# A change to a kernel

A Trainium2 kernel in raw Bass. Each change is traced through the code before it is run; then its result is given, and at the end why.

## The inputs

The reference program's inputs, by name, type and shape:

~~~text
x: float32 [6250, 256]
src: int32 [200000]
dst: int32 [200000]
L0_gnn_W: float32 [3, 256, 256]
L0_gnn_al: float32 [3, 8, 32]
L0_gnn_ar: float32 [3, 8, 32]
L0_gnn_b: float32 [3, 256]
L0_mix_Wq: float32 [256, 256]
L0_mix_Wkv: float32 [512, 256]
L0_mix_Wproj: float32 [256, 256]
L0_mix_bproj: float32 [256]
L0_ffn_gamma: float32 [256]
L0_ffn_beta: float32 [256]
L0_ffn_Wr: float32 [256, 8]
L0_ffn_br: float32 [8]
L0_ffn_W1: float32 [8, 256, 512]
L0_ffn_b1: float32 [8, 512]
L0_ffn_W2: float32 [8, 512, 256]
L0_ffn_b2: float32 [8, 256]
~~~

## The kernel

This version passes the check below. Parts that the changes do not touch are left out, as marked.

~~~python
import numpy as np
import concourse.bass as bass
from concourse import mybir
from contextlib import ExitStack
F32 = mybir.dt.float32
BF16 = mybir.dt.bfloat16
I32 = mybir.dt.int32
U32 = mybir.dt.uint32
U16 = mybir.dt.uint16
ALU = mybir.AluOpType
ACT = mybir.ActivationFunctionType
AX = mybir.AxisListType
P = 128
# ... lines 14 to 19 left out
NT = -(-N // P)
NP = NT * P
CH = 4
SLOT = CH * P
RING = 4
LISTS = 2 * RING
BATCH = 4
LEAST = 5
CTL = 11
BLK = P + P // D
THIRD = 21846
CELL = 64
SHIFT = (SLOT // CELL).bit_length() - 1
CELLS = 32
EP = CELLS * CELL * P
# ... lines 35 to 40 stand in the diff
ROW = MSG + 2 * H
UV = 2 * H
PARTS = 3
EXPERTS = 8
HID = 512
HB = HID // P
SLOPE = 0.2
# ... lines 48 to 77 left out
def build(nc, a, out):
    es = ExitStack()
    with es:
        def sb(name, shape, dt=F32):
            return es.enter_context(nc.sbuf_tensor(name, shape, dt))
        def sem(name):
            return es.enter_context(nc.semaphore(name))
        table = [nc.dram_tensor(f"table{l}", (NP, ROW), F32).ap() for l in range(LAYERS)]
# ... lines 86 to 93 stand in the diff
        ones = kc[:, K_ONE:K_ONE + P]
        node = kc[:, K_NODE:K_PREV]
        base, valid = kc[:, K_BASE:K_VALID], kc[:, K_VALID:K_CELL]
        res = sb("res", [P, NT, C])
        wext = sb("wext", [P, LAYERS, 2, EXT])
        b_bc = sb("b_bc", [P, LAYERS, C])
        bproj = sb("bproj", [P, C])
# ... lines 101 to 112 left out
        meta = sb("meta", [P, LISTS, CH, 2], I32)
        dstb = sb("dstb", [P, LISTS, SLOT], U16)
        iota_t = sb("iota_t", [P, P])
        gat = sb("gat", [P, RING, CH, ROW])
        dl = sb("dl", [P, CH])
        sel = sb("sel", [P, CH, P])
        selT = sb("selT", [P, SLOT], BF16)
        lg2 = sb("lg2", [P, CH, UV])
        lg = sb("lg", [P, CH, H])
        msg = sb("msg", [P, 2, CH, MSG])
        zb = sb("zb", [P, MSG], BF16)
        ctl = sb("ctl", [1, NT, CTL], I32)
        small = sb("small", [P, 256])
        ismall = sb("ismall", [P, 64], I32)
# ... lines 127 to 130 left out
        xn = sb("xn", [P, 2, C])
        xT = sb("xT", [P, 2, 2, P])
        hrow = sb("hrow", [P, 2, ROW])
        rec = sb("rec", [P, H])
        region = sb("region", [P, 3584])
        dcell = region[:, 0:CELLS * CELL].bitcast(I32).rearrange("p (a b) -> p a b", b=CELL)
        albc = region[:, 2048:2048 + LAYERS * C].rearrange("p (l c) -> p l c", c=C)
# ... lines 138 to 145 stand in the diff
        second = msg[:, 1, :, :].rearrange("p c m -> p (c m)")
        mv = second[:, 0:2 * NT].rearrange("p (t w) -> p t w", w=2)
        rstd = second[:, 2 * NT:3 * NT]
        seg = msg[:, 0, :, :].rearrange("p c m -> p (c m)")[:, 0:H * P].rearrange("p (h n) -> p h n", h=H)
        uv = region[:, 256:256 + NT * UV].rearrange("p (t w) -> p t w", w=UV)
        neg = region[:, 256:768]
        epos = region[:, 768:1280]
# ... lines 153 to 163 left out
        mi8 = region[:, 1830:1838].bitcast(U32)
        def by_head(x):
            return x.rearrange("p (h d) -> p h d", h=H)
        bank = [es.enter_context(nc.psum_tensor(f"bank{i}", [P, 512], F32)) for i in range(8)]
        acc = bank[0]
        uv_p = bank[2]
        y_psum = (bank[1], bank[7])
# ... lines 171 to 185 stand in the diff
        xT_out = [sem("xT_out0"), sem("xT_out1")]
        h_done, hp_free = ([sem(f"{n}{l}") for l in range(LAYERS)] for n in ("h_done", "hp_free"))
        row_out = [[sem(f"row_out{l}_{b}") for b in range(1 if l else 2)] for l in range(LAYERS)]
        (meta_in, list_ready, gathered, selT_ready, uv_ready, logit_ready, ex_ready,
         slot_done, tile_first, tile_last, agg_done, acc_free) = (
            [sem(f"{n}{l}") for l in range(LAYERS)] for n in (
                "meta_in", "list_ready", "gathered",
                "selT_ready", "uv_ready", "logit_ready", "ex_ready", "slot_done", "tile_first", "tile_last",
                "agg_done", "acc_free"))
        xo_ready, xoT_psum, xoT_ready = (
# ... lines 196 to 203 stand in the diff
            sem, ("xnT_in", "mix_psum", "exp_ready", "kq_ready", "mix_free", "q_out",
                  "ctx_done", "ctx_ready"))
        qT_in, at_psum, at_ready, atT_psum, ats_ready, o_psum, o_free = map(
            sem, ("qT_in", "at_psum", "at_ready", "atT_psum", "ats_ready", "o_psum", "o_free"))
        f_var, f_std = sem("f_var"), sem("f_std")
        f_xn, f_tp, f_xT, f_lg, f_d, f_t, f_w, f_wT_p, f_wT, f_h, f_g, f_y, f_yd, f_acc = map(
            sem, ("f_xn", "f_tp", "f_xT", "f_lg", "f_d", "f_t", "f_w", "f_wT_p", "f_wT", "f_h", "f_g",
                  "f_y", "f_yd", "f_acc"))
        f_out = sem("f_out")
# ... lines 213 to 216 left out
        def tile_slots(eng, T, columns=(3, 9)):
            row = ctl[0:1, bass.ds(T, 1), columns[0]:columns[1]].rearrange("a b c -> a (b c)")
            _, values = nc.values_load_multi_w_load_instructions(row, engines=[eng.engine], min_val=0, max_val=TOTAL_MAX)
            return values
        def tile_loads(eng, T):
            row = ctl[0:1, bass.ds(T, 1), 0:5].rearrange("a b c -> a (b c)")
            _, values = nc.values_load_multi_w_load_instructions(row, engines=[eng.engine], min_val=0, max_val=EP - SLOT)
            return values
        def ring_rounds(eng):
            return eng.value_load(ctl[0:1, 0:1, 10:11].rearrange("a b c -> a (b c)"), min_val=NT // LISTS, max_val=TOTAL_MAX // LISTS)
        def exact_asked(eng, l):
            eng.wait_ge(ctl_in, 16)
            eng.wait_ge(span_ready, l + 1)
            return eng.value_load(span_flag, min_val=0, max_val=1)
        @block.sync
        def _(sp):
            sp.dma_start(dcell, a["dst"].rearrange("(p a b) -> p a b", p=P, b=CELL)).then_inc(d_in, 16)
            sp.dma_start(kc[:], a["consts"]).then_inc(k_in, 16)
            for l in range(LAYERS):
                sp.dma_start(wext[:, l, :, 0:C], a["W"][l].rearrange("(k p) c -> p k c", p=P)).then_inc(w_in, 16)
            sp.dma_start(albc, a["al"].rearrange("(a l) c -> a l c", a=1).to_broadcast([P, LAYERS, C])).then_inc(w_in, 16)
            sp.dma_start(arbc, a["ar"].rearrange("(a l) c -> a l c", a=1).to_broadcast([P, LAYERS, C])).then_inc(w_in, 16)
            sp.dma_start(res[:], a["x"].rearrange("(t p) c -> p t c", p=P)).then_inc(x_in, 16)
            for dst, src in ((b_bc[:], a["b"].rearrange("(a l) c -> a l c", a=1).to_broadcast([P, LAYERS, C])),
# ... lines 241 to 249 left out
                sp.dma_start(dst, src).then_inc(late_in, 16)
            sp.wait_ge(d16_ready, 1)
            sp.dma_start(dst16_d.rearrange("(p e) -> p e", p=P), d16).then_inc(d16_out, 16)
            sp.wait_ge(ctl_ready, 1)
            sp.dma_start(ctl_d, ismall[0:NT, 16:16 + CTL]).then_inc(ctl_out, 16)
            sp.wait_ge(ctl_out, 16)
            sp.dma_start(ctl[:], ctl_d.rearrange("(a t) c -> a t c", a=1)).then_inc(ctl_in, 16)
            def first_store(T, b):
                sp.wait_ge(xT_ready, T + 1)
                sp.dma_start(xnT_d[bass.ds(T, 1), :, :].rearrange("a p c -> (a p) c"),
                             xT[:, b, :, :].rearrange("p a b -> p (a b)")).then_inc(xT_out[b], 16)
                sp.wait_ge(hp_free[0], T + 3)
                sp.dma_start(table[0][bass.ds(T * P, P), :], hrow[:, b, :]).then_inc(row_out[0][b], 16)
            first_store(0, 0)
            with sp.Fori(0, NT // 2) as i:
                first_store(2 * i + 1, 1)
                first_store(2 * i + 2, 0)
            sp.wait_ge(ctl_in, 16)
            sp.wait_ge(d16_out, 16)
            for l in range(LAYERS):
                def edges_of(g, start, first):
                    return nc.s_assert_within(start + (g - first) * SLOT, 0, EP - SLOT,
                                              skip_runtime_bounds_check_because="a tile's slots end inside the padding")
                with sp.If(exact_asked(sp, l) > 0), sp.Fori(0, NT) as T:
# ... lines 274 to 287 stand in the diff
                                 ).then_inc(meta_in[l], 16)
                if l == 0:
                    sp.wait_ge(lists_kept, 1)
                    rounds = ring_rounds(sp)
                sp.wait_ge(slot_done[l], BATCH - 1)
                load_batch(0)
                sp.wait_ge(meta_in[l], 32)
# ... lines 295 to 301 stand in the diff
            sp.wait_ge(f_out, 16 * (NT + 2))
        @block.gpsimd
        def _(pool):
            pool.memset(zb[:], 0.0).then_inc(zeros_ready, 1)
            pool.memset(hrow[:], 1.0).then_inc(zeros_ready, 1)
# ... lines 307 to 328 stand in the diff
                    pool.indirect_dma_start(gat[:, r, c, :], None, table[l],
                                            bass.IndirectOffsetOnAxis(meta[:, m, c, 0:1].bitcast(U32), 0),
                                            bounds_check=NP - 1, oob_is_err=False).then_inc(s_done, 16)
                def announce(r, turn):
                    pool.wait_ge(slot_in[l][r], 16 * CH * turn)
                    pool.sem_inc(gathered[l], 1)
                for b in range(len(row_out[l])):
                    if ROWS[l][b]:
                        pool.wait_ge(row_out[l][b], ROWS[l][b])
                with pool.If(exact_asked(pool, l) > 0), pool.Fori(0, NT) as T:
# ... lines 339 to 345 stand in the diff
                pool.wait_ge(slot_done[l], AHEAD)
                for c in range(CH):
                    gather_row(1, 1, c, slot_in[l][1])
                with pool.Fori(0, rounds) as i:
                    for j in range(LISTS):
# ... lines 351 to 359 stand in the diff
                                announce(before, 2 * i + j // RING + 1)
                announce(1, 2 * rounds + 1)
        @block.scalar
        def _(act):
            def row_copy(T, b, l, turn, psum):
                act.wait_ge(row_out[l][b], 16 * turn)
# ... lines 366 to 368 left out
                act.activation(eler[:, bass.ds(T, 1), :].rearrange("p a c -> p (a c)"), psum[:, C:EXT], ACT.Copy).then_inc(hp_free[l], 1)
# ... lines 370 to 374 left out
            def deviations(T, count, turn):
                act.wait_ge(var_ready, turn)
                act.activation(rstd[:, bass.ds(T, count)], rstd[:, bass.ds(T, count)], ACT.Sqrt).then_inc(std_ready, 1)
            deviations(0, 3, 1)
            def first_copy(T, b, turn):
                act.wait_ge(xT_out[b], 16 * turn)
# ... lines 381 to 388 left out
            with act.Fori(0, NT // 2 - 1) as i:
# ... lines 390 to 398 left out
            def gelu(T, e):
                act.wait_ge(f_h, EXPERTS * T + e + 1)
                for k in range(HB):
                    last = act.activation(gT[:, e % 2, k, :], bank[5 + e % 2][:, k * P:(k + 1) * P], ACT.Gelu,
                                          bias=b1[:, e * HB + k:e * HB + k + 1])
                last.then_inc(f_g, 1)
            def to_features(T):
                act.wait_ge(f_tp, T + 1)
                for c in range(2):
                    act.activation(xT[:, 0, c, :], tp[:, c * P:(c + 1) * P], ACT.Identity,
# ... lines 409 to 415 left out
            def store_tile(T):
                act.wait_ge(f_acc, T + 1)
                act.wait_ge(f_out, 16 * (T + 2))
                act.dma_start(out[bass.ds(T * P, P), :], yacc[:, bass.ds(T % 2, 1), :].rearrange("p a c -> p (a c)")
                              ).then_inc(f_out, 16)
            for l in range(LAYERS):
# ... lines 422 to 433 left out
                def turned(T):
                    act.wait_ge(xoT_psum[l], T + 1)
                    act.activation(xT[:, 0, :, :].rearrange("p a b -> p (a b)"), tp[:, 0:C], ACT.Copy).then_inc(xoT_ready[l], 1)
                def next_rows(T):
                    row_copy(T, 0, l + 1, T + 1, hp)
                    act.drain()
                    act.dma_start(table[l + 1][bass.ds(T * P, P), :], hrow[:, 0, :]).then_inc(row_out[l + 1][0], 16)
                def pairs(T, after):
                    shift, first, end1, end2, last, _ = tile_slots(act, T)
                    n0, n1, n2, n3 = (act.snap(v + shift) for v in (first, end1, end2, last))
                    weigh(n0)
                    after(0)
                    with act.Fori(n0 + 1, n1) as n:
                        weigh(n)
                    after(1)
                    with act.Fori(n1, n2) as n:
                        weigh(n)
                    after(2)
                    with act.Fori(n2, n3) as n:
# ... lines 453 to 456 left out
                def tile(T, previous):
                    def after(part):
                        if part == 1 and previous is not None:
                            turned(previous)
                        if part == 2:
                            if l == 0:
                                act.wait_ge(mix_psum, T + 1)
                                act.wait_ge(mix_free, T + 1)
                                act.activation(vx[:, 0:C], bank[5][:, C:2 * C], ACT.Copy)
                                act.activation(neg[:, 0:C], bank[5][:, 0:C], ACT.Relu, scale=-1.0)
# ... lines 467 to 476 left out
                        if part == 3 and l == 1:
                            act.wait_ge(atT_psum, T + 1)
                            act.activation(ats, bank[7][:, 0:C], ACT.Copy).then_inc(ats_ready, 1)
                        if part == 4 and l == 0:
                            act.wait_ge(kq_ready, T + 1)
                            act.dma_start(qT_d[bass.ds(T, 1), :, :].rearrange("a p c -> (a p) c"), kq[:, C:2 * C]).then_inc(q_out, 16)
# ... lines 483 to 510 left out
                def load_input(T):
                    act.dma_start(xnTs.rearrange("p b n -> p (b n)"),
                                  xnT_d[bass.ds(T, 1), :, :].rearrange("a p c -> (a p) c")).then_inc(xnT_in, 16)
                def load_queries(T):
                    act.dma_start(qTs.rearrange("p b n -> p (b n)"),
                                  qT_d[bass.ds(T, 1), :, :].rearrange("a p c -> (a p) c")).then_inc(qT_in, 16)
# ... lines 517 to 523 left out
                if l + 1 < LAYERS:
                    tile(0, None)
                    with act.Fori(1, NT) as T:
# ... lines 527 to 530 left out
                else:
# ... lines 532 to 538 left out
                    with act.Fori(3, NT) as T:
# ... lines 540 to 548 left out
        def _(dve):
            dve_v = nc.vector
            def res_tile(T):
                return res[:, bass.ds(T, 1), :].rearrange("p a c -> p (a c)")
            dve.wait_ge(k_in, 16)
            dve.wait_ge(d_in, 16)
            lo, hi = small[:, 0:CELLS], small[:, 32:32 + CELLS]
            dve_v.tensor_reduce(lo, dcell, AX.X, ALU.min)
            dve_v.tensor_reduce(hi, dcell, AX.X, ALU.max)
            top = small[:, 64:64 + NT]
# ... lines 559 to 561 left out
            h1 = hit[:, 0:NC].rearrange("p (t c) -> p t c", t=NT)
            h2 = hit[:, NC:2 * NC].rearrange("p (t c) -> p t c", t=NT)
# ... lines 564 to 569 left out
            fl = small[:, 128:128 + 2 * NT].rearrange("p (w t) -> p w t", w=2)
            for w, at in ((0, K_CELL), (1, K_CINV)):
                dve_v.tensor_tensor(h2, h1, kc[:, at:at + CELLS].unsqueeze(1).to_broadcast(cells), ALU.mult)
# ... lines 573 to 577 left out
            lf = small[:, 240:244]
            dve_v.tensor_reduce(lf[0:NT, 0:1], tp[0:NT, 0:P], AX.X, ALU.max)
            dve_v.tensor_reduce(lf[0:NT, 1:2], tp[0:NT, P:2 * P], AX.X, ALU.max)
# ... lines 581 to 588 left out
            dve_v.tensor_scalar(d16.rearrange("p (s c q) -> p s c q", c=CH, q=P),
                                dcell.rearrange("p a b -> p (a b)").rearrange("p (s q c) -> p s c q", c=CH, q=P),
# ... lines 591 to 594 left out
            for at in range(2):
                dve_v.tensor_scalar(ismall[0:NT, 2 + at:3 + at], ismall[0:NT, at:at + 1], SHIFT, None, ALU.logical_shift_right)
            dve.drain()
            span = small[:, 236:256]
            low, high, end, held, rows, share, ring, last = (span[0:NT, at:at + 1] for at in range(8))
# ... lines 600 to 609 left out
            dve_v.tensor_tensor(share, rows, tp[0:NT, 258:259], ALU.is_equal)
# ... lines 611 to 614 left out
            pairs_before, slots_before, slots_all, share_next = (tp[0:NT, at:at + 1] for at in (260, 261, 264, 268))
            dve_v.tensor_tensor(ring, slots_before, share, ALU.subtract)
            dve_v.tensor_scalar(ismall[0:NT, 4:5], slots_all, -1.0, float(LISTS * TOTAL_MAX + 1), ALU.mult, ALU.add)
# ... lines 618 to 634 left out
            dve_v.tensor_scalar(out_ctl[:, 0:1], low, float(SLOT), None, ALU.mult)
# ... lines 636 to 654 left out
            hv = hit[:, 0:LAYERS * 2 * C].rearrange("p (l k c) -> p l k c", l=LAYERS, k=2)
            hr = hit[:, 0:LAYERS * 2 * C].rearrange("p (l h d) -> p l h d", l=LAYERS * 2, h=H)
            wflat = wext[:, :, :, :].rearrange("p l k c -> p (l k) c")
            for src, at in ((albc, C), (arbc, C + UV)):
                for l in range(LAYERS):
                    dve_v.tensor_tensor(hv[:, l], wext[:, l, :, 0:C], src[:, l:l + 1, :].to_broadcast([P, 2, C]), ALU.mult)
                dve.drain()
# ... lines 662 to 668 stand in the diff
            slot_of = small[:, 5:6]
            covers, below = sel[0:NT, 0, :], sel[0:NT, 1, :]
            out_ctl, low = ismall[0:NT, 16:16 + CTL], small[0:NT, 236:237]
            dve_v.tensor_copy(begins, out_ctl[:, 9:10])
            dve_v.tensor_copy(ends, out_ctl[:, 2:3])
            dve_v.tensor_copy(number, out_ctl[:, 4:5])
            dve_v.memset(small[0:NT, 1:2], 1.0)
            dve_v.tensor_copy(slot_of, node[:, 0:1])
            dve.drain()
            dve_v.tensor_tensor(offset, low, number, ALU.subtract)
            dve.drain()
            def find_lists(b, j):
                dve_v.tensor_scalar(below, iota[0:NT, :], begins, None, ALU.is_ge)
                dve.drain()
                dve_v.scalar_tensor_tensor(covers, iota[0:NT, :], ends, below, ALU.is_le, ALU.mult).then_inc(mask_ready, 1)
# ... lines 684 to 702 stand in the diff
                dve.drain()
                for j in range(count):
                    dve_v.bn_aggr(bag[:, j, :], bst[:, j, :])
                dve.drain()
                dve_v.tensor_copy(mv[:, bass.ds(T, count), :], bag[:, 0:count, :])
# ... lines 708 to 714 stand in the diff
                dve.wait_ge(xn_free, T + 1)
                dve_v.tensor_scalar(xn[:, b, :], res_tile(T), mv[:, bass.ds(T, 1), 0:1].rearrange("p a b -> p (a b)"),
                                    rstd[:, bass.ds(T, 1)], ALU.subtract, ALU.mult).then_inc(xn_ready, 1)
            dve.wait_ge(x_in, 16)
            stats(0, 3)
            inverse(0, 3, 1)
            first(0, 0)
            with dve.Fori(0, NT // 2 - 1) as i:
# ... lines 723 to 733 left out
            def largest_two(T):
                lgt, mx, i8 = (rt[:, at:at + 8] for at in (R_LOGIT, R_MAX, R_INDEX))
# ... lines 736 to 756 left out
            def out_tile(T):
                return yacc[:, bass.ds(T % 2, 1), :].rearrange("p a c -> p (a c)")
# ... lines 759 to 789 left out
            def exact_maxima(l):
                dve.sem_inc(seg_free[l], 1)
                with dve.If(exact_asked(dve, l) > 0), dve.Fori(0, NT) as T:
                    shift, first, _, _, last, _ = tile_slots(dve, T)
                    dve_v.memset(seg, LOW)
                    with dve.Fori(first, last + 1) as g:
                        dve.wait_ge(seg_rows[l], 16 * CH * (g + shift))
                        dve_v.tensor_scalar(dl[:], meta[:, 0, :, 1:2].rearrange("p c w -> p (c w)"),
                                            base[:, bass.ds(T, 1)], None, ALU.subtract)
                        dve.drain()
                        for c in range(CH):
                            dve_v.tensor_scalar(sel[:, c, :], iota, dl[:, c:c + 1], LOW, ALU.not_equal, ALU.mult)
                        dve.drain()
                        for c in range(CH):
                            for h in range(H):
                                dve_v.scalar_tensor_tensor(seg[:, h, :], sel[:, c, :], gat[:, 0, c, MSG + h:MSG + h + 1],
# ... lines 806 to 810 left out
                    for b in range(2):
                        dve_v.tensor_reduce(small[:, 96 + b * H // 2:96 + (b + 1) * H // 2],
                                            bank[6 + b][:, :].rearrange("p (h e) -> p h e", h=H // 2), AX.X, ALU.max)
                    dve.drain()
                    dve_v.tensor_copy(uv[:, bass.ds(T, 1), 0:H].rearrange("p a h -> p (a h)"), small[:, 96:96 + H])
                    dve.drain()
            def reference_logits(l):
                ext = eler[:, :, :].rearrange("p t c -> p c t")
                dve_v.tensor_reduce(small[:, 0:H], ext[:, 0:H, :], AX.X, ALU.max)
                dve_v.tensor_reduce(small[:, H:2 * H], ext[:, 0:H, :], AX.X, ALU.min)
                dve.drain()
                dve_v.tensor_scalar(small[:, H:2 * H], small[:, H:2 * H], -1.0, None, ALU.mult)
                dve.drain()
                dve.sem_inc(extremes, 1)
                dve.wait_ge(extremesT, l + 1)
                dve_v.tensor_reduce(small[0:2 * H, 16:17], tp[0:2 * H, 0:P], AX.X, ALU.max)
                dve.drain()
                dve_v.tensor_scalar(small[0:2 * H, 32:48], ident[0:2 * H, 0:2 * H], small[0:2 * H, 16:17], None, ALU.mult)
                dve.drain()
                dve.sem_inc(spread, 1)
                dve.wait_ge(spread_done, l + 1)
                dve_v.tensor_copy(small[:, 64:80], tp[:, 0:2 * H])
                dve.drain()
                dve_v.tensor_tensor(small[:, 80:80 + H], small[:, 64:64 + H], small[:, 64 + H:80], ALU.add)
                dve_v.tensor_copy(uv[:, :, 0:H], small[:, 64:64 + H].unsqueeze(1).to_broadcast([P, NT, H]))
                dve.drain()
                dve_v.tensor_reduce(small[:, 88:89], small[:, 80:80 + H], AX.X, ALU.max)
                dve.drain()
                dve_v.tensor_scalar(span_flag, small[0:1, 88:89], SAFE, None, ALU.is_gt).then_inc(span_ready, 1)
# ... lines 840 to 847 left out
                c = hit[:, 0:NT * H].rearrange("p (t h) -> p t h", h=H)
# ... lines 849 to 856 left out
                rest = hit[:, 1024:1024 + NT * UV].rearrange("p (t c) -> p t c", c=UV)
# ... lines 858 to 861 left out
                dve.drain()
                dve_v.tensor_copy(part[1], rest)
                dve.drain()
                dve_v.tensor_tensor(rest, rest, part[1], ALU.subtract)
                dve.drain()
                dve_v.tensor_copy(part[2], rest).then_inc(uvb_ready, 1)
            dve_v.memset(uvb[:, NT, :, :], 0.0)
            for l in range(LAYERS):
                dve.wait_ge(hp_free[l], NT + (2 if l == 0 else 1))
                reference_logits(l)
                dve.drain()
                dve.sem_inc(slot_done[l], AHEAD)
                dve.sem_inc(selT_ready[l], AHEAD)
                dve.sem_inc(agg_done[l], 1)
                dve.sem_inc(acc_free[l], 1)
                dve.wait_ge(ctl_in, 16)
                if l == 1:
                    dve.sem_inc(o_free, 1)
# ... lines 880 to 882 left out
                def selectT(g, T, done):
                    dve.wait_ge(list_ready[l], g)
                    dve_v.tensor_scalar(selT[:], dstb[:, bass.ds(g % LISTS, 1), :].rearrange("p a e -> p (a e)"),
                                        node[:, bass.ds(T, 1)], None, ALU.is_equal).then_inc(done, 1)
                selectT(1, 0, selT_first)
                def rows_of(g):
                    return gat[:, bass.ds(g % RING, 1), :, :].rearrange("p a c w -> p (a c) w")
                def logits(T, g, n, g_next, T_next, opening=False):
                    dve.wait_ge(uv_ready[l], n)
                    dve_v.tensor_reduce(lg2[:], uv_p[:, 0:CH * PARTS * UV].rearrange("p (c k w) -> p c w k", k=PARTS, w=UV), AX.X, ALU.add)
                    dve.drain()
                    if opening:
                        dve_v.tensor_scalar(iota_t[:], iota, base[:, bass.ds(T, 1)], None, ALU.add)
# ... lines 896 to 900 left out
                def messages(g, n):
                    dve.wait_ge(ex_ready[l], n)
                    dve_v.scalar_tensor_tensor(
                        msg[:, bass.ds(n % 2, 1), :, :].rearrange("p a c (h d) -> p (a c) h d", h=H),
                        ex_p.unsqueeze(3).to_broadcast([P, CH, H, D + 1]), 1.0,
                        rows_of(g)[:, :, 0:MSG].rearrange("p c (h d) -> p c h d", h=H), ALU.min, ALU.mult)
                def select(g, n, done):
                    dve.wait_ge(agg_done[l], n)
                    dve_v.tensor_tensor(sel[:], iota_t[:].unsqueeze(1).to_broadcast([P, CH, P]),
                                        meta[:, bass.ds(g % LISTS, 1), :, 1:2].rearrange("p a c w -> p (a c) w").to_broadcast([P, CH, P]),
# ... lines 911 to 934 left out
                def pairs(T, previous, after):
                    shift, first = tile_slots(dve, T, (3, 5))
                    n_first = dve.snap(first + shift)
# ... lines 938 to 942 left out
                        divide(previous, n_first)
                    select(first, n_first, tile_first[l])
                    if l + 1 == LAYERS:
                        end1, end2, last, g_next, unshared = tile_slots(dve, T, (5, 10))
                    if previous is not None:
                        if l + 1 < LAYERS:
# ... lines 949 to 955 stand in the diff
                        dve.drain()
                        dve.sem_inc(slot_done[l], 1)
                    after(0)
                    for part, (begin, end) in enumerate(((first + 1, end1), (end1, end2), (end2, last))):
                        with dve.Fori(begin, end) as g:
                            n = dve.snap(g + shift)
# ... lines 962 to 965 left out
                    n_last = dve.snap(last + shift)
# ... lines 967 to 970 left out
                def attend(T):
                    at_p = bank[5][:, 0:2 * BLK].rearrange("p (b n) -> p b n", b=2)
# ... lines 973 to 979 left out
                def attended(T):
                    dve.wait_ge(o_psum, T + 1)
                    dve_v.tensor_tensor(res_tile(T), res_tile(T), bank[6][:, 0:C], ALU.add).then_inc(o_free, 1)
                def tile(T, previous):
                    def after(part):
                        if l == 0 and part == 3:
# ... lines 986 to 988 left out
                            dve_v.tensor_copy(vx[:, C:C + 1], valid[:, bass.ds(T, 1)])
                            dve_v.scalar_tensor_tensor(kq[:, 0:C], bank[5][:, 0:C], 0.0, epos[:, 0:C], ALU.max, ALU.add)
# ... lines 991 to 996 left out
                if l + 1 < LAYERS:
                    tile(0, None)
                    with dve.Fori(1, NT) as T:
                        tile(T, T - 1)
                    shift, _, _, _, last, _ = tile_slots(dve, NT - 1)
                    divide(NT - 1, dve.snap(last + shift + 1))
# ... lines 1003 to 1005 left out
                else:
# ... lines 1007 to 1018 left out
                    with dve.Fori(3, NT) as T:
                        last_tile(T, T - 2, T - 1, T - 3)
                    shift, _, _, _, last, _ = tile_slots(dve, NT - 1)
                    divide(NT - 1, dve.snap(last + shift + 1))
# ... lines 1023 to 1030 left out
                if l == 0:
                    dve.wait_ge(ctx_done, 1)
                    mask = kc[:, K_MASK:K_MASK + P]
                    for b in range(2):
                        dve_v.tensor_tensor(ctxk[:, b, 0:P], bank[6 + b][:, b * P:(b + 1) * P], mask, ALU.mult)
                        dve_v.tensor_scalar(ctxk[:, b, P:BLK], mask.rearrange("p (h d) -> p h d", d=D)[:, :, 0], bank[6 + b][:, C:C + 1], None, ALU.mult)
# ... lines 1037 to 1039 left out
        def _(pe):
            pe.wait_ge(k_in, 16)
            pe.wait_ge(flags_ready, 1)
            fl = small[:, 128:128 + 2 * NT].rearrange("p (w t) -> p w t", w=2)
            pe.matmul(tp[0:NT, 0:P], fl[:, 0, :], ident, start=True, stop=True)
            pe.matmul(tp[0:NT, P:2 * P], fl[:, 1, :], ident, start=True, stop=True).then_inc(flagsT_ready, 1)
            pe.wait_ge(ranges_ready, 1)
            pe.matmul(tp[0:NT, 258:259], kc[0:NT, K_PREV:K_PREV + NT], small[0:NT, 238:239], start=True, stop=True).then_inc(prev_ready, 1)
            pe.wait_ge(slots_ready, 1)
            held = small[0:NT, 239:242]
            pe.matmul(tp[0:NT, 260:263], kc[0:NT, K_TRI:K_TRI + NT], held, start=True, stop=True)
            pe.matmul(tp[0:NT, 263:266], ones[0:NT, 0:NT], held, start=True, stop=True)
            pe.matmul(tp[0:NT, 266:269], kc[0:NT, K_NEXT:K_NEXT + NT], held, start=True, stop=True).then_inc(sums_ready, 1)
            pe.wait_ge(ctl_ready, 1)
            pe.wait_ge(ext_ready, 1)
# ... lines 1055 to 1063 stand in the diff
                    last = pe.matmul(hp[:, 0:EXT], xT[:, b, k, :], wext[:, l, k, :], start=(k == 0), stop=(k == 1))
                    if k == 0 and s_before is not None:
                        last.then_inc(s_before, 1)
                last.then_inc(h_done[l], 1)
            def turn_tile(src, s_done, tp=tp):
                pe.transpose(tp[:, 0:P], src[:, 0:P], ident)
                pe.transpose(tp[:, P:2 * P], src[:, P:C], ident).then_inc(s_done, 1)
# ... lines 1071 to 1077 left out
            with pe.Fori(0, NT // 2) as i:
# ... lines 1079 to 1092 left out
            def turn_weights(T):
                pe.wait_ge(f_w, T + 1)
                pe.matmul(hp[0:EXPERTS, P:2 * P], rt[:, R_W:R_W + EXPERTS], ident, start=True, stop=True).then_inc(f_wT_p, 1)
            def up(e):
                for k in range(HB):
                    for c in range(2):
                        last = pe.matmul(bank[5 + e % 2][:, k * P:(k + 1) * P], w1[:, e, c, k * P:(k + 1) * P],
# ... lines 1100 to 1135 left out
            for l in range(LAYERS):
                pe.wait_ge(extremes, l + 1)
                pe.matmul(tp[0:2 * H, 0:P], small[:, 0:2 * H], ident, start=True, stop=True).then_inc(extremesT, 1)
                pe.wait_ge(spread, l + 1)
                pe.matmul(tp[:, 0:2 * H], ones[0:2 * H, :], small[0:2 * H, 32:48], start=True, stop=True).then_inc(spread_done, 1)
                def prepare(T):
                    for c in range(CH):
                        last = pe.matmul(uv_p[:, c * PARTS * UV:(c + 1) * PARTS * UV], selT[:, c * P:(c + 1) * P],
                                         uvb[:, bass.ds(T, 1), :, :].rearrange("p a k w -> p (a k w)"), start=True, stop=True)
# ... lines 1145 to 1148 left out
                with pe.If(exact_asked(pe, l) > 0), pe.Fori(0, NT) as T:
                    pe.wait_ge(seg_max[l], T + 1)
                    for h in range(H):
                        last = pe.transpose(bank[6 + h // 4][:, (h % 4) * P:(h % 4 + 1) * P], seg[:, h, :], ident)
                    last.then_inc(seg_turned[l], 1)
                pe.wait_ge(uvb_ready, l + 1)
                if l == 0:
                    pe.wait_ge(late_in, 16 * LATE)
                    pe.sem_inc(mix_free, 1)
                    for b in range(2):
                        zeros(bank[6 + b][:, 0:C + 1], True, False)
                pe.wait_ge(selT_first, l + 1)
                prepare(0)
                def aggregate(m, opens=False, closes=False):
                    for c in range(CH):
                        last = pe.matmul(acc[:, 0:MSG], sel[:, c, :], msg[:, bass.ds(m % 2, 1), c, :].rearrange("p a m -> p (a m)"),
                                         start=opens and c == 0, stop=closes and c + 1 == CH)
                    last.then_inc(agg_done[l], 1)
                def pairs(T, after, opening=None):
                    shift, first = tile_slots(pe, T, (3, 5))
                    m0 = pe.snap(first + AHEAD)
                    n0 = pe.snap(m0 + shift)
# ... lines 1171 to 1173 left out
                    m1, m2, m3 = (pe.snap(v + AHEAD) for v in tile_slots(pe, T, (5, 8)))
# ... lines 1175 to 1178 left out
                    for part, (begin, end) in enumerate(((m0 + 1, m1), (m1, m2), (m2, m3))):
                        with pe.Fori(begin, end) as m:
                            n = pe.snap(m + shift)
# ... lines 1182 to 1185 left out
                    n3 = pe.snap(m3 + shift)
# ... lines 1187 to 1197 left out
                def tile(T, previous):
                    def after(part):
                        if part == 0 and previous is not None:
                            turn_last(previous)
                        if part == 1:
                            if previous is not None:
                                project_last(previous)
                            if l == 0:
                                pe.wait_ge(xnT_in, 16 * (T + 1))
                                for c in range(2):
                                    pe.matmul(bank[5][:, :], xnTs[:, c, :], wkvT[:, c, :], start=(c == 0), stop=(c == 1))
# ... lines 1209 to 1213 left out
                            else:
                                pe.wait_ge(ctx_ready, 1)
                                pe.wait_ge(qT_in, 16 * (T + 1))
                                for b in range(2):
                                    last = pe.matmul(bank[5][:, b * BLK:(b + 1) * BLK], qTs[:, b, :], ctxk[:, b, :], start=True, stop=True)
                                last.then_inc(at_psum, 1)
                        if part == 4 and l == 0:
                            pe.wait_ge(kq_ready, T + 1)
                            for b in range(2):
                                last = pe.matmul(bank[6 + b][:, 0:C + 1], kq[:, b * P:(b + 1) * P], vx, start=False, stop=False)
                            last.then_inc(mix_free, 1)
                        if part == 3 and l == 1:
                            pe.wait_ge(at_ready, T + 1)
                            turn_tile(att, atT_psum, bank[7])
                        if part == 4 and l == 1:
                            pe.wait_ge(ats_ready, T + 1)
                            pe.wait_ge(o_free, T + 1)
                            for b in range(2):
                                last = pe.matmul(bank[6][:, 0:C], ats[:, b * P:(b + 1) * P], wpT[:, b, :], start=(b == 0), stop=(b == 1))
                            last.then_inc(o_psum, 1)
                    pairs(T, after)
                if l + 1 < LAYERS:
                    tile(0, None)
                    with pe.Fori(1, NT) as T:
# ... lines 1238 to 1240 left out
                else:
# ... lines 1242 to 1246 left out
                    with pe.Fori(3, NT) as T:
# ... lines 1248 to 1254 left out
                if l == 0:
                    zeros(bank[6][:, 0:C + 1], False, True)
                    zeros(bank[7][:, 0:C + 1], False, True).then_inc(ctx_done, 1)
def kernel(**inputs):
# ... lines 1259 to 1261 left out
    edges = np.zeros((EP, 2), np.int32)
    edges[:, 1] = NO_NODE
    edges[:E, 0] = v["src"]
    edges[:E, 1] = v["dst"]
    x = np.zeros((NP, C), np.float32)
    x[:N] = v["x"]
    named = {
        "x": x, "edges": edges.reshape(-1), "dst": np.ascontiguousarray(edges[:, 1]), "consts": constants(),
# ... lines 1270 to 1277 left out
    for name, array in named.items():
        arrays[f"in_{name}"] = np.ascontiguousarray(array)
        aps[name] = nc.dram_tensor(f"in_{name}", array.shape, mybir.dt.from_np(array.dtype), kind="ExternalInput").ap()
    out = nc.dram_tensor("out_x", (NP, C), F32, kind="ExternalOutput").ap()
# ... lines 1282 to 1285 left out
~~~

## The check

Each version is built for the chip and then run in the instruction-level simulator with its race detector on. The run must end, and the outputs must be finite and agree with the reference within bounds. A version can fail by a data race, a semaphore race, a deadlock, NaN or inf, wrong values, a read of memory that it has not written, or a refusal by the build. The simulator fills memory that was never written with NaN and refuses most reads of bytes that still belong to an earlier tile.

## Change 1, to the kernel above

~~~diff
--- before.py
+++ after.py
@@ -35,6 +35,7 @@
 NO_NODE = 65535
 SLOTS_MAX = EP // SLOT + LISTS
 TOTAL_MAX = NT * SLOTS_MAX
+ROUNDS = TOTAL_MAX // P + 9
 BIG = 4096
 EXT = C + 3 * H
 MSG = H * (D + 1)
@@ -86,8 +87,8 @@
         xnT_d = nc.dram_tensor("xnT_d", (NT, P, C), F32).ap()
         qT_d = nc.dram_tensor("qT_d", (NT, P, C), F32).ap()
         ctl_d = nc.dram_tensor("ctl_d", (NT, CTL), I32).ap()
-        row_lists = nc.dram_tensor("row_lists", ((TOTAL_MAX + 8 * P) * SLOT * 2,), I32).ap()
-        dst_lists = nc.dram_tensor("dst_lists", ((TOTAL_MAX + 8 * P) * SLOT,), U16).ap()
+        row_lists = nc.dram_tensor("row_lists", (ROUNDS * P * SLOT * 2,), I32).ap()
+        dst_lists = nc.dram_tensor("dst_lists", (ROUNDS * P * SLOT,), U16).ap()
         dst16_d = nc.dram_tensor("dst16_d", (EP,), U16).ap()
         kc = sb("kc", [P, K_ALL])
         ident, iota = kc[:, K_ID:K_IOTA], kc[:, K_IOTA:K_BASE]
@@ -138,8 +139,7 @@
         arbc = region[:, 2816:2816 + LAYERS * C].rearrange("p (l c) -> p l c", c=C)
         d16 = msg[:, 0, :, :].rearrange("p c m -> p (c m)")[:, 0:EP // P // 2].bitcast(U16)
         hit = gat[:, :, :, :].rearrange("p a b c -> p (a b c)")
-        kept_rows = hit[:, 2048:2048 + 2 * SLOT].bitcast(I32)
-        kept_dst = hit[:, 3072:3072 + SLOT // 2].bitcast(U16)
+        kept_rows = hit[:, 0:4 * 2 * SLOT].rearrange("p (j w) -> p j w", j=4)
         list_at = ismall[:, 40:44]
         xnTs = region[:, 0:256].rearrange("p (b n) -> p b n", b=2)
         span_flag = ismall[0:1, 8:9]
@@ -171,15 +171,17 @@
         q_psum = bank[1][:, 0:C]
         tp = hp = bank[3]
         ex_p = bank[4][:, 0:CH * H].rearrange("p (c h) -> p c h", h=H)
+        turned_p = (bank[6], bank[7]), (bank[0], bank[1])
         first_tp, first_hp = (tp, bank[2]), (bank[4], bank[5])
         bias_p = y_psum[1][:, C:2 * C]
         x_in, k_in, w_in, d_in, late_in = map(sem, ("x_in", "k_in", "w_in", "d_in", "late_in"))
         ext_ready, var_ready, std_ready, flags_ready, flagsT_ready, slots_ready, sums_ready, ctl_ready = map(
             sem, ("ext_ready", "var_ready", "std_ready", "flags_ready", "flagsT_ready", "slots_ready", "sums_ready",
                   "ctl_ready"))
-        std_taken = sem("std_taken")
-        mask_ready, offset_ready, at_written, at_free, rows_in, rows_kept, lists_kept = map(
-            sem, ("mask_ready", "offset_ready", "at_written", "at_free", "rows_in", "rows_kept", "lists_kept"))
+        turn_taken = sem("turn_taken")
+        mask_ready, offset_ready, at_written, rows_in, rows_real, rows_turned, rows_whole, rows_kept, lists_kept = map(
+            sem, ("mask_ready", "offset_ready", "at_written", "rows_in", "rows_real", "rows_turned", "rows_whole",
+                  "rows_kept", "lists_kept"))
         ctl_out, ctl_in, zeros_ready = sem("ctl_out"), sem("ctl_in"), sem("zeros_ready")
         ranges_ready, prev_ready, d16_ready, d16_out = map(sem, ("ranges_ready", "prev_ready", "d16_ready", "d16_out"))
         xn_ready, xn_free, xT_psum, xT_ready = map(sem, ("xn_ready", "xn_free", "xT_psum", "xT_ready"))
@@ -196,8 +198,8 @@
             [sem(f"{n}{l}") for l in range(LAYERS - 1)] for n in ("xo_ready", "xoT_psum", "xoT_ready"))
         seg_free, seg_meta, seg_rows, seg_max, seg_turned = (
             [sem(f"{n}{l}") for l in range(LAYERS)] for n in ("seg_free", "seg_meta", "seg_rows", "seg_max", "seg_turned"))
-        extremes, extremesT, spread, spread_done, span_ready, uvb_ready, slot_taken, seg_taken, round_taken = map(
-            sem, ("extremes", "extremesT", "spread", "spread_done", "span_ready", "uvb_ready", "slot_taken", "seg_taken", "round_taken"))
+        extremes, extremesT, spread, spread_done, span_ready, uvb_ready = map(
+            sem, ("extremes", "extremesT", "spread", "spread_done", "span_ready", "uvb_ready"))
         selT_first = sem("selT_first")
         slot_in = [[sem(f"slot_in{l}_{r}") for r in range(RING)] for l in range(LAYERS)]
         xnT_in, mix_psum, exp_ready, kq_ready, mix_free, q_out, ctx_done, ctx_ready = map(
@@ -274,14 +276,15 @@
                     start, _, last, shift, first = tile_loads(sp, T)
                     with sp.Fori(first, last + 1) as g:
                         sp.wait_ge(seg_free[l], g + shift)
-                        sp.sem_inc(seg_taken, 1)
+                        sp.sem_inc(turn_taken, 1)
                         sp.dma_start(meta[:, 0, :, :].rearrange("p c w -> p (c w)"),
                                      a["edges"][bass.ds(2 * edges_of(g, start, first), SLOT * 2)].rearrange("(p f) -> p f", p=P)
                                      ).then_inc(seg_meta[l], 16)
+                turned_lists = row_lists.rearrange("(r p k f) -> r p k f", p=P, k=P // BATCH, f=BATCH * CH * 2)
                 def load_batch(b):
                     half = (b % 2) * BATCH
-                    sp.dma_start(meta[:, bass.ds(half, BATCH), :, :].rearrange("p s c w -> p s (c w)"),
-                                 row_lists[bass.ds(b * (BATCH * SLOT * 2), BATCH * SLOT * 2)].rearrange("(s p f) -> p s f", s=BATCH, p=P)
+                    sp.dma_start(meta[:, bass.ds(half, BATCH), :, :].rearrange("p s c w -> p (s c w)"),
+                                 turned_lists[bass.ds(b // (P // BATCH), 1), :, bass.ds(b % (P // BATCH), 1), :].rearrange("r p k f -> p (r k f)")
                                  ).then_inc(meta_in[l], 16)
                     sp.dma_start(dstb[:, bass.ds(half, BATCH), :].rearrange("p s e -> p (s e)"),
                                  dst_lists[bass.ds(b * (BATCH * SLOT), BATCH * SLOT)].rearrange("(a e) -> a e", a=1).to_broadcast([P, BATCH * SLOT])
@@ -295,7 +298,7 @@
                 sp.sem_inc(list_ready[l], BATCH - 1)
                 with sp.Fori(1, LISTS // BATCH * rounds + 1) as b:
                     sp.wait_ge(slot_done[l], BATCH * b + (BATCH - 1))
-                    sp.sem_inc(slot_taken, 1)
+                    sp.sem_inc(turn_taken, 1)
                     load_batch(b)
                     sp.wait_ge(meta_in[l], 32 * b + 32)
                     sp.sem_inc(list_ready[l], BATCH)
@@ -307,22 +310,29 @@
             pool.wait_ge(ctl_in, 16)
             rounds = ring_rounds(pool)
             pool.wait_ge(d16_out, 16)
-            def keep_lists(b, j):
+            def fetch_lists(i, j):
                 at = bass.IndirectOffsetOnAxis(list_at[:, j:j + 1].bitcast(U32), 0)
-                turn = pool.snap(32 * b + 32)
-                pool.wait_ge(at_written, b + 1)
-                pool.sem_inc(round_taken, 1)
-                pool.indirect_dma_start(kept_rows, None, a["edges"].rearrange("(s w) -> s w", w=2 * SLOT), at).then_inc(rows_in, 16)
-                pool.indirect_dma_start(kept_dst, None, dst16_d.rearrange("(s w) -> s w", w=SLOT), at).then_inc(rows_in, 16)
-                pool.wait_ge(rows_in, turn)
-                pool.sem_inc(at_free, 1)
-                pool.dma_start(row_lists[bass.ds(b * (P * SLOT * 2), P * SLOT * 2)].rearrange("(p w) -> p w", p=P), kept_rows).then_inc(rows_kept, 16)
-                pool.dma_start(dst_lists[bass.ds(b * (P * SLOT), P * SLOT)].rearrange("(p w) -> p w", p=P), kept_dst).then_inc(rows_kept, 16)
-                pool.wait_ge(rows_kept, turn)
-                pool.sem_inc(round_taken, 1)
+                pool.wait_ge(at_written, pool.snap(4 * i + (j + 1)))
+                pool.sem_inc(turn_taken, 1)
+                pool.indirect_dma_start(kept_rows[:, j, :].bitcast(I32), None, a["edges"].rearrange("(s w) -> s w", w=2 * SLOT), at).then_inc(rows_in, 16)
+                pool.indirect_dma_start(dstb[:, j, :], None, dst16_d.rearrange("(s w) -> s w", w=SLOT), at).then_inc(rows_in, 16)
+            def keep_destinations(i, j):
+                pool.dma_start(dst_lists[bass.ds((4 * i + j) * (P * SLOT), P * SLOT)].rearrange("(p w) -> p w", p=P), dstb[:, j, :]).then_inc(rows_kept, 16)
+            def keep_rows(i, j):
+                pool.wait_ge(rows_whole, pool.snap(4 * i + (j + 3)))
+                pool.sem_inc(turn_taken, 1)
+                pool.dma_start(row_lists[bass.ds((4 * i + j) * (P * SLOT * 2), P * SLOT * 2)].rearrange("(p w) -> p w", p=P),
+                               kept_rows[:, j, :].bitcast(I32)).then_inc(rows_kept, 16)
             with pool.Fori(0, (rounds + 65) // 64) as i:
                 for j in range(4):
-                    keep_lists(pool.snap(4 * i + j), j)
+                    fetch_lists(i, j)
+                pool.wait_ge(rows_in, pool.snap(128 * i + 128))
+                for j in range(4):
+                    keep_destinations(i, j)
+                for j in range(4):
+                    keep_rows(i, j)
+                pool.wait_ge(rows_kept, pool.snap(128 * i + 128))
+                pool.sem_inc(turn_taken, 1)
             pool.sem_inc(lists_kept, 1)
             for l in range(LAYERS):
                 def gather_row(m, r, c, s_done):
@@ -339,7 +349,7 @@
                     shift, first, _, _, last, _ = tile_slots(pool, T)
                     with pool.Fori(first, last + 1) as g:
                         pool.wait_ge(seg_meta[l], 16 * (g + shift))
-                        pool.sem_inc(seg_taken, 1)
+                        pool.sem_inc(turn_taken, 1)
                         for c in range(CH):
                             gather_row(0, 0, c, seg_rows[l])
                 pool.wait_ge(list_ready[l], 1)
@@ -351,9 +361,9 @@
                         m, before, r = (j + 2) % LISTS, (j + 1) % RING, (j + 2) % RING
                         if m % BATCH == 0:
                             pool.wait_ge(list_ready[l], LISTS * i + j + 2)
-                            pool.sem_inc(round_taken, 1)
+                            pool.sem_inc(turn_taken, 1)
                         pool.wait_ge(slot_done[l], LISTS * i + (j + 2 + AHEAD - RING))
-                        pool.sem_inc(round_taken, 1)
+                        pool.sem_inc(turn_taken, 1)
                         for c in range(CH):
                             gather_row(m, r, c, slot_in[l][r])
                             if c + 2 == CH:
@@ -662,7 +672,7 @@
                 dve_v.tensor_reduce(wflat[:, :, at:at + H], hr, AX.X, ALU.add)
                 dve.drain()
             dve_v.tensor_scalar(wflat[:, :, C + H:C + UV], wflat[:, :, C:C + H], SLOPE, None, ALU.mult).then_inc(ext_ready, 1)
-            dve.sem_inc(at_free, 4)
+            dve.sem_inc(rows_whole, 2)
             dve.wait_ge(ctl_in, 16)
             groups = dve.snap((ring_rounds(dve) + 65) // 64)
             begins, ends, offset, number = (small[0:NT, at:at + 1] for at in (2, 3, 0, 4))
@@ -684,19 +694,33 @@
                 dve.drain()
                 dve_v.tensor_scalar(small[0:NT, 2:4], small[0:NT, 2:4], -float(P), None, ALU.add)
                 dve.wait_ge(offset_ready, b + 1)
-                dve.sem_inc(std_taken, 1)
+                dve.sem_inc(turn_taken, 1)
                 dve_v.tensor_tensor(small[:, 6:7], tp[:, 273:274], slot_of, ALU.mult)
                 dve.drain()
                 dve_v.tensor_tensor(small[:, 6:7], small[:, 6:7], tp[:, 272:273], ALU.add)
                 dve_v.tensor_scalar(slot_of, slot_of, float(P), None, ALU.add)
                 dve.drain()
-                dve.wait_ge(at_free, b + 1)
-                dve.sem_inc(std_taken, 1)
                 dve_v.tensor_copy(list_at[:, j:j + 1], small[:, 6:7]).then_inc(at_written, 1)
                 dve.drain()
+            def real_rows(j):
+                dve_v.tensor_copy(kept_rows[:, j, :], kept_rows[:, j, :].bitcast(I32)).then_inc(rows_real, 1)
+            def whole_rows(i, j):
+                dve.wait_ge(rows_turned, dve.snap(4 * i + (j + 1)))
+                dve.sem_inc(turn_taken, 1)
+                for half in range(2):
+                    last = dve_v.tensor_copy(kept_rows[:, j, :].bitcast(I32).rearrange("p (s f) -> p f s", f=2 * CH)[:, half * CH:(half + 1) * CH, :],
+                                             turned_p[j % 2][half][:].rearrange("p (f s) -> p f s", f=CH))
+                last.then_inc(rows_whole, 1)
             with dve.Fori(0, groups) as i:
                 for j in range(4):
                     find_lists(dve.snap(4 * i + j), j)
+                dve.wait_ge(rows_in, dve.snap(128 * i + 128))
+                dve.sem_inc(turn_taken, 1)
+                real_rows(0)
+                for j in range(1, 4):
+                    real_rows(j)
+                    whole_rows(i, j - 1)
+                whole_rows(i, 3)
             def stats(T, count):
                 for j in range(count):
                     dve_v.bn_stats(bst[:, j, :], res_tile(T + j))
@@ -708,7 +732,7 @@
                 dve_v.tensor_scalar(rstd[:, bass.ds(T, count)], bag[:, 0:count, 1], EPS, None, ALU.add).then_inc(var_ready, 1)
             def inverse(T, count, turn):
                 dve.wait_ge(std_ready, turn)
-                dve.sem_inc(std_taken, 1)
+                dve.sem_inc(turn_taken, 1)
                 dve_v.reciprocal(rstd[:, bass.ds(T, count)], rstd[:, bass.ds(T, count)])
                 dve.drain()
             def first(T, b):
@@ -949,7 +973,7 @@
                             activate(previous)
                         else:
                             dve.drain()
-                        dve.sem_inc(std_taken, 1)
+                        dve.sem_inc(turn_taken, 1)
                         with dve.Fori(unshared, first + 2):
                             dve.sem_inc(slot_done[l], 1)
                     else:
@@ -1055,9 +1079,17 @@
             pe.wait_ge(zeros_ready, 2)
             pe.sem_inc(xn_free, 2)
             pe.wait_ge(ctl_in, 16)
-            with pe.Fori(0, 4 * ((ring_rounds(pe) + 65) // 64)) as b:
-                pe.wait_ge(mask_ready, b + 1)
-                pe.matmul(tp[:, 272:274], sel[0:NT, 0, :], small[0:NT, 0:2], start=True, stop=True).then_inc(offset_ready, 1)
+            with pe.Fori(0, (ring_rounds(pe) + 65) // 64) as i:
+                for j in range(4):
+                    pe.wait_ge(mask_ready, pe.snap(4 * i + (j + 1)))
+                    pe.matmul(tp[:, 272:274], sel[0:NT, 0, :], small[0:NT, 0:2], start=True, stop=True).then_inc(offset_ready, 1)
+                for j in range(4):
+                    pe.wait_ge(rows_real, pe.snap(4 * i + (j + 1)))
+                    pe.wait_ge(rows_whole, pe.snap(4 * i + (j + 1)))
+                    for f in range(2 * CH):
+                        last = pe.transpose(turned_p[j % 2][f // CH][:, (f % CH) * P:(f % CH + 1) * P],
+                                            kept_rows[:, j, :].rearrange("p (q f) -> p f q", f=2 * CH)[:, f, :], ident)
+                    last.then_inc(rows_turned, 1)
             def project(T, l, b, hp, s_before=None):
                 pe.wait_ge(hp_free[l], T + 1)
                 for k in range(2):
~~~

### Trace

1. Hunks in order.
 - `ROUNDS` is new; `row_lists` and `dst_lists` are resized with it.
 - `kept_rows` becomes four blocks `hit[:, 0:4096]`, where it was `hit[:, 2048:3072]`; `kept_dst` goes and `dstb[:, j, :]` replaces it.
 - `turned_p` names banks (6,7) and (0,1).
 - Semaphores: `turn_taken` replaces `std_taken`, `slot_taken`, `seg_taken` and `round_taken`; `at_free` goes; `rows_real`, `rows_turned`, `rows_whole` are new.
 - SP: `load_batch` reads `turned_lists`.
 - Pool: fetch four, keep destinations, keep rows.
 - DVE: `rows_whole` seeded with 2; `real_rows`, `whole_rows`; renamed increments.
 - PE: four offset matmuls, then 32 transposes per group.

2. Sizes. SLOT=512, EP=262144, so SLOTS_MAX=520. `ROUNDS*P` is at least TOTAL_MAX+8*128+1, so neither list shrinks. Groups are `(rounds+65)//64`, four rounds each; with rounds at most TOTAL_MAX/8 the rounds written number at most about TOTAL_MAX/128+4, under ROUNDS. The last batch loaded is b=2*rounds, whose round is b//32, at most TOTAL_MAX/128. Lists needed are 8*rounds+4; lists written are 512*((rounds+65)//64), which is at least 8*(rounds+2). In bounds.

3. Does `hit` hold 4096 floats? `bank[6 + h // 4]` with two banks points to H=8, and C=256 gives D=32, MSG=264, ROW=280. RING*CH*ROW=4480. It fits.

4. Layout. Transpose f reads `kept_rows[s, q*8+f]` and writes bank half f//4, column (f%4)*128+s, partition q. `whole_rows` puts it at `kept_rows[q, s*8+f]`. The store puts that at q*1024+s*8+f of the round. `turned_lists` has p stride 1024, k stride 32, f 32 wide, so batch k takes slots 4k..4k+3 as s'*8+f. The old load gave `meta[q, s', f]` = row[s'][q*8+f]; the new one gives the same. For b=33: r=1, k=1, slots 132..135, as before. Merging size-1 dims r and k matches merges such as `ctl[0:1, bass.ds(T, 1), 3:9]` as `a (b c)`, where the strides do not meet either.

5. Values. Int32 becomes fp32 in place, element on element at 4 bytes each, so the two ports overlap at equal positions only. Node numbers up to 65535 are exact below 2^24, and fp32 PSUM words go back to int32. Each transpose output is 128 fp32 columns; four fill a bank exactly. The DVE takes one PSUM input in each copy. These are legal.

6. Semaphore counts for the first group. DVE: four `find_lists`, `at_written` reaches 4. Pool issues eight gathers, `rows_in` 128. DVE: `real_rows(0)`, `real_rows(1)`, then `whole_rows` waits `rows_turned>=1`. PE j=0 needs `rows_whole>=1` and j=1 needs 2, both met by the seed; j=2 needs 3, that is block 0 copied out of banks 6,7, and `real_rows(2)` follows that copy. j=3 needs 4, block 1. Pool stores j after `rows_whole>=j+3`, the seed plus blocks 0..j. At i=1, j=0 PE needs 5: block 2 of the group before, the last user of (6,7). No cycle.

7. Can `list_at` be overwritten early with `at_free` gone? DVE's next group follows `dve.wait_ge(rows_in, dve.snap(128 * i + 128))`, the full count of all eight gathers. Closed. The Trainium skill's page on DMA says only the full count means all data landed; both `rows_in` and `rows_kept` are awaited at 128 per group, with no later DMA able to feed them early: the next gathers come after Pool's `rows_kept` wait and need DVE's next `at_written`.

8. Reuse of `dstb` and `kept_rows` between groups: Pool waits `rows_kept` for eight stores before fetching again. First use of `kept_rows`: DVE's `hv`/`hr` work in the same bytes precedes `at_written` with drains between. First reload of `dstb` by SP follows `lists_kept`. Closed.

9. `turn_taken` is raised by SP, Pool and DVE, but no printed line waits on it, so no wait can be met by mixed increments.

10. Banks 0, 1, 6, 7 after the loop: PE may run on after transposing block 3 while DVE still copies (0,1). PE's later printed writes there, `zeros(bank[6 + b]...)` and `aggregate`, follow `uvb_ready`, raised by DVE well after its copies. No printed line before that touches them.

11. Next users of `hit` after the last group. Formerly the kept data lay at 2048..3328. `c = hit[:, 0:NT * H]` and `rest = hit[:, 1024:1024 + NT * UV]` belong to DVE's per-layer preparation ending in `uvb_ready`. `fl` in `small`, which is 256 wide, requires 128+2*NT<=256, NT<=64, so `rest` ends by 2048, below the old buffer. The new blocks cover 0..4095: `c` falls in block 0 and `rest` in block 1.

12. Is DVE's write of `rest` at layer 0, such as `tensor_tensor(rest, rest, part[1], ALU.subtract)`, ordered after Pool's last `row_lists` stores, which read blocks 0 and 1? The stores' completion is known through `rows_kept` to Pool, then `lists_kept` to SP. DVE's printed waits from `whole_rows(i, 3)` to there are `x_in`, `std_ready`, `xn_free`, `hp_free[0]`, `extremesT`, `spread_done`. These come from loads, ACT and PE; ACT in turn waits on `xT_out` and `row_out`, raised by SP in `first_store`, before SP waits on `lists_kept`. None passes through Pool after the stores.

13. Could the preparation come after `selectT(1, 0, selT_first)`, whose `list_ready` does follow `lists_kept`? `dve.sem_inc(slot_done[l], AHEAD)` precedes `selectT` and releases `gat` to gathers, so scratch in `gat` must be finished before it. That places the `rest` writes ahead of any list wait. Lines 840-847 and 849-861 are partly left out; a wait on `lists_kept` there would close this, but the old disjoint placement needed none and the diff adds none.

14. Weighing. The group protocol, layout, bounds and operands close. What stays open is a write-after-read: Pool's DMA reading `kept_rows` blocks 0 and 1 against DVE's layer-0 scratch in the same SBUF bytes. In time the stores probably finish long before, so values would be right, but no printed semaphore orders them and the race detector would report it. The forecast is a data race, with doubt left by the unprinted lines.

Verdict before the run: it fails with a data race (chance of passing: 38 in 100).

### Result

The version failed with a data race.

~~~text
RaceCondition: Single-core race (core 0)
WRITE(gat) without proper synchronization with prior op READ(gat) that updates rows_kept to 80, but this WRITE only waited on rows_kept >= 0. The prior op is SDMA packets on SWDGE queue 0 (qPoolDynamic) engines 0,1,2,3,4,5,6,7,8,9,10,11,12,13,14,15 (#12 on engine 0).
Prior Instruction I-715 :  PL DMACopy out=[dt.int32@row_lists_set:R[Pool_tmp_713][[1024, 128], [1, 1024]], R64[Pool_bcreg1_lo:Pool_bcreg1_hi]] in=[dt.int32@gat_set:[[4480, 128], [1, 1024]], R64[Pool_bcreg1_lo:Pool_bcreg1_hi]] queue=qPoolDynamic mode=Copy oob_is_err=True cce_op=AluOpType.bypass single_packet=False ant_dge_precooked=False  update:S[rows_kept]+=16
Current Instruction I-3577 : DVE TensorTensor out=[dt.float32@gat_set:[[4480, 128], [1, 392]]] in=[dt.float32@region_set+256:[[3584, 128], [16, 49], [1, 8]], dt.float32@region_set+264:[[3584, 128], [16, 49], [1, 8]]] op=AluOpType.max 
~~~

## Trying a fix

Steps 11 to 14 found it. `I-715` is block 0's row store, the fifth, hence `rows_kept` 80; `I-3577` writes `c`, 49*8=392 words, over that block. DVE needs the stores' completion before its layer-0 scratch; `lists_kept` carries it, and one wait covers `c` and `rest`.

~~~diff
--- before.py
+++ after.py
@@ -893,4 +893,6 @@
             for l in range(LAYERS):
                 dve.wait_ge(hp_free[l], NT + (2 if l == 0 else 1))
+                if l == 0:
+                    dve.wait_ge(lists_kept, 1)
                 reference_logits(l)
                 dve.drain()
~~~

Pool raises `lists_kept` only after `rows_kept` has reached its full count, so the DVE scratch in `gat` follows every store. Pool's list work needs only DVE and PE work placed earlier, so the wait closes no cycle; SP's wait on the same count is unaffected, and no space or total changes. The remaining risk is a second race in left-out lines on the newly used banks or bytes, which the first message may have hidden. Chance of passing: 87 in 100.

The patched version passed the check.

The run confirms that DVE's wait on `lists_kept` closes the reported race and that no second fault shows; the patched version was not run on a chip. It is a cure and keeps the change. It gives up DVE's `reference_logits(0)` overlapping the stores; a wait before `c = hit[:, 0:NT * H]` might spare it, but that was not run, and the lines just before it are left out. "needs only DVE and PE work" is false: Pool also waits on SP's `ctl_in` and `d16_out`.

## Why change 1 failed

The deciding rule comes from the message and the code: a compute write on another engine than the one that issued the earlier DMA needs a wait that covers that DMA's read of the same bytes. Before the change, disjoint bytes protected this pair.

The order is missing on a chip too; the Trainium skill's architecture overview calls unsynchronised access to the same memory a real hazard. A block overwritten before its store reads it could put wrong node indices into `row_lists`. Whether a store is ever that late was not run.

The trace in hindsight. The forecast was right. Step 11 decided it ("`c` falls in block 0"), and step 12 found no order after the stores. Step 12 worked with `rest`; the reported write fits `c`.

Step 10 is false: "No printed line before that touches them". PE's `pe.transpose(bank[6 + h // 4]...` in the `exact_asked` branch stands before `pe.wait_ge(uvb_ready, l + 1)`. It still follows DVE's copies, through `span_ready`.

Step 12's list omits `dve.wait_ge(seg_rows[l], ...)`, a wait on Pool's gathers after the stores, but only inside the `If` of `exact_maxima`, whose call is not printed. Steps 12 and 13 rested on left-out lines; the message settles that no wait there covered the stores.

To carry over. When staging data for DMA stores moves or grows inside a shared scratch buffer, list every other view of that buffer by word range, and check that each later compute writer, on another engine than the one that issued the stores, is ordered after the stores' completion, by its own wait or through a chain of waits.
